# A change to a kernel

A Trainium2 kernel in raw Bass. Each change is traced through the code before it is run; then its result is given, and at the end why.

## The inputs

From the reference program:

~~~python
kernel_name = 'mk_gnn_preln_d4_gnn_r32_1e4fd7'
~~~

The reference program's inputs, by name, type and shape:

~~~text
x: float32 [3125, 256]
src: int32 [50000]
dst: int32 [50000]
edge_attr_64: float32 [50000, 64]
edge_weight: float32 [50000]
L1_gnn_Wq: float32 [256, 256]
L1_gnn_bq: float32 [256]
L1_gnn_Wk: float32 [256, 256]
L1_gnn_bk: float32 [256]
L1_gnn_Wv: float32 [256, 256]
L1_gnn_bv: float32 [256]
L1_gnn_We: float32 [256, 64]
L1_gnn_Wskip: float32 [256, 256]
L1_gnn_bskip: float32 [256]
L2_gnn_W0: float32 [256, 256]
L2_gnn_att_src0: float32 [1, 8, 32]
L2_gnn_att_dst0: float32 [1, 8, 32]
L2_gnn_b0: float32 [256]
L2_gnn_W1: float32 [64, 256]
L2_gnn_att_src1: float32 [1, 1, 64]
L2_gnn_att_dst1: float32 [1, 1, 64]
L2_gnn_b1: float32 [64]
L3_gnn_W: float32 [256, 256]
L3_gnn_W_e: float32 [64, 256]
L3_gnn_att_src: float32 [8, 32]
L3_gnn_att_dst: float32 [8, 32]
L3_gnn_att_edge: float32 [8, 32]
L3_gnn_bias: float32 [256]
L3_gnn_gamma: float32 [256]
L3_gnn_beta: float32 [256]
~~~

## The kernel

This version passes the check below. Parts that the changes do not touch are left out, as marked.

~~~python
from contextlib import ExitStack, contextmanager
import math
import numpy as np
import concourse.bass as bass
from concourse import mybir
F32 = mybir.dt.float32
I32 = mybir.dt.int32
BF16 = mybir.dt.bfloat16
ALU = mybir.AluOpType
ACT = mybir.ActivationFunctionType
AX = mybir.AxisListType
P = 125
N = 3125
ROWS = 128
NT = N // P
E = 50000
ET = E // P
D = 256
ED = 64
H = 8
# ... lines 21 to 27 left out
TC = ET // 4
BEYOND = 1e9
UB = 2
# ... lines 31 to 35 left out
    def __init__(self, eng, sem, base=0):
        self.eng, self.sem, self.base, self.n = eng, sem, base, 0
# ... lines 38 to 50 left out
        ph.sem = take
# ... lines 52 to 89 left out
                c.then(dve.tensor_scalar(con["after"][:], con["iota"][:, 0:128], con["part"][:, 0:1], None, ALU.is_gt))
def rotation_list_phase(nc, con, w_e, src_e, dst_e, fields, prefixes, ends):
    with phase(nc) as ph:
        sb = lambda n, s, d=F32: ph.enter_context(nc.sbuf_tensor(n, s, d))
        sem = lambda n: ph.sem(n)
        ident, after, ones = con["ident"], con["after"], con["ones"]
# ... lines 96 to 104 left out
        ps_t = ph.enter_context(nc.psum_tensor("l0_pst", [128, 512], F32))
# ... lines 106 to 110 left out
        with nc.Block() as block:
# ... lines 112 to 129 left out
            def _(pe):
# ... lines 131 to 135 left out
                for k in range(4):
                    to = ps_t[0:TC, k * P:(k + 1) * P]
                    pe.matmul(to, ver[:, k * TC:(k + 1) * TC], after[0:P, 0:P], start=True, stop=False)
                    pe.matmul(to, ver[:, k * TC:(k + 1) * TC], ident[0:P, 0:P], start=False, stop=False)
                    mm = pe.matmul(to, off[:, k * TC:(k + 1) * TC], ones[0:1, 0:P], start=False, stop=True)
# ... lines 141 to 209 left out
def rotation_phase(nc, con, fields_of, prefixes, ends, MT, later_loads):
    with phase(nc) as ph:
        sb = lambda n, s, d=F32: ph.enter_context(nc.sbuf_tensor(n, s, d))
        sem = lambda n: ph.sem(n)
        ident, after, iota, iota1, part = (con[k] for k in ("ident", "after", "iota", "iota1", "part"))
# ... lines 215 to 240 left out
        psum = lambda n, w=512: ph.enter_context(nc.psum_tensor(n, [128, w], F32))
# ... lines 242 to 264 left out
        with nc.Block() as block:
            @block.sync
            def _(sp):
                for to, at, brought in later_loads:
                    sp.dma_start(to, at).then_inc(brought, 16)
            @block.gpsimd
            def _(pool):
                STEPS_OF = 3
                def seek(m, q):
# ... lines 274 to 277 left out
                    for u in U:
                        pool.indirect_dma_start(out=prefix[:, q, u, :], out_offset=None, in_=prefixes,
                                                in_offset=bass.IndirectOffsetOnAxis(ap=coli[:, q, u:u + 1], axis=0)).then_inc(found[q], 32 // UB)
                def fetch(m, q):
# ... lines 282 to 289 left out
                    for u in U:
                        pool.indirect_dma_start(out=got[:, q, u, :], out_offset=None, in_=fields_of,
                                                in_offset=bass.IndirectOffsetOnAxis(ap=at[:, q, u:u + 1], axis=0)).then_inc(loaded[q], 32 // UB)
# ... lines 293 to 601 left out
PAIR = 2
USED = (ET // PAIR + NT - 1) * PAIR
# ... lines 604 to 610 left out
G = 4
GP = G // PAIR
# ... lines 613 to 620 left out
RUN = 16
CHUNKS = STEPS // RUN
assert RUN * H == 128 and RUN == STAIRS * PAIR
# ... lines 624 to 627 left out
def graph_work(nc, ph, con, g, src2, dst2, dst_e, live, targets, a, w):
    sb = lambda n, s, d=F32: ph.enter_context(nc.sbuf_tensor(n, s, d))
    sem = lambda n: ph.sem(n)
    ident, ones, part = con["ident"], con["ones"], con["part"]
    B = NT - 1
    lasti, lastf, lt = sb("g_lasti", [B, ET], I32), sb("g_lastf", [B, ET]), sb("g_lt", [B, ET // PAIR])
# ... lines 634 to 648 left out
    folded, dv, iot, loaded, compared, counted, kset, gathered, turned = (
        sem(f"g_{n}") for n in ("folded", "dve", "iota", "loaded", "compared", "counted", "kset", "gathered", "turned"))
    lived, written, divided, brought, nextset, ended, padded = (
        sem(f"g_{n}") for n in ("lived", "written", "divided", "brought", "nextset", "ended", "padded"))
    class work:
        @staticmethod
        def sync(sp):
            sp.dma_start(lasti[:], dst_e[P - 1:P, :].to_broadcast([B, ET])).then_inc(loaded, 16)
            for to, at in loads:
                sp.dma_start(to, at).then_inc(brought, 16)
# ... lines 659 to 671 left out
        def gpsimd(pool):
            pool.iota(stepi[:].rearrange("b (i j) -> b i j", j=PAIR), [[1, STEPS // PAIR], [0, PAIR]], base=0, channel_multiplier=0).then_inc(iot, 1)
            pool.memset(g["srcs"][:], 0).then_inc(padded, 1)
            pool.wait_ge(kset, 1)
            for j in range(4):
                for k, table in enumerate((src2, dst2)):
                    pool.indirect_dma_start(out=got[:, k, j, :], out_offset=None, in_=table,
                                            in_offset=bass.IndirectOffsetOnAxis(ap=kidx[:, j:j + 1], axis=0)).then_inc(gathered, 16)
# ... lines 680 to 696 left out
        def compare(dve, c):
# ... lines 698 to 703 left out
            c.then(dve.tensor_scalar(lt[:], lastf[:, PAIR - 1::PAIR], cut[:, 0:1], None, ALU.is_lt))
            c.then(dve.tensor_reduce(cut[:, 1:2], lt[:], AX.X, ALU.add))
            c.then(dve.tensor_scalar(cut[:, 2:3], cut[:, 1:2], float(ET // PAIR - 1), part[0:B, 0:1], ALU.min, ALU.add))
            dve.tensor_scalar(comp[:], stepf[:], cut[:, 2:3], None, ALU.is_gt).then_inc(compared, 1)
        @staticmethod
        def choose(dve, c):
            dve.wait_ge(counted, 1)
            c.then(dve.tensor_copy(tcol[:], ps_c))
            c.then(dve.tensor_scalar(kcol[:], tcol[:], -float(PAIR), None, ALU.mult))
# ... lines 713 to 719 left out
        def stairs(dve, c):
            tg = trow[:].rearrange("a (r j) -> a r j", j=PAIR * STAIRS)[:, :, ::PAIR]
# ... lines 722 to 728 left out
        def fold(dve, c):
# ... lines 730 to 732 left out
            for name, s, d in (("l2", "l2s", "l2d"), ("l3", "l3s", "l3d")):
                for half in range(2):
                    for j, v in enumerate((s, d)):
                        jobs.append((w[name][:, half, 0:D], att[v][:], w[name][:, half, D + j * H:D + (j + 1) * H], 128))
# ... lines 737 to 743 left out
        def live(dve, c):
            dve.wait_ge(gathered, 128)
# ... lines 746 to 769 left out
def dense_phase(nc, con, layer, X, acc, ntab, weight, width, bias, tables, base=None, settle=False, loads=(), graph=None, borders=None):
    U = 5
    GROUPS = NT // U
    with phase(nc) as ph:
        sb = lambda n, s, d=F32: ph.enter_context(nc.sbuf_tensor(f"d{layer}_{n}", s, d))
        sem = lambda n: ph.sem(f"d{layer}_{n}")
# ... lines 776 to 784 left out
        ps_t = [ph.enter_context(nc.psum_tensor(f"d{layer}_pst{b}", [128, 512], F32)) for b in range(2)]
# ... lines 786 to 807 left out
        with nc.Block() as block:
# ... lines 809 to 939 left out
            def _(act):
# ... lines 941 to 946 left out
                def copied(i, u):
                    act.wait_ge(tset, i * U + u + 1)
                    act.copy(ht[:, u], ps_t[u % 2][:, 0:2 * P].rearrange("p (a m) -> p a m", a=2)).then_inc(tcopied, 1)
                def body(i):
# ... lines 951 to 957 left out
                    copied(i, 0)
                    copied(i, 1)
                    if not last(i):
                        root(i + 1)
                    for u in range(2, U):
                        copied(i, u)
# ... lines 964 to 997 left out
                    if work and i == 3:
                        work.turn(pe)
                if work:
                    work.count(pe)
                run(pe, body)
            if stores:
                @block.sync
                def _(sp):
                    for to, at in loads:
                        sp.dma_start(to, at).then_inc(brought, 16)
                    if borders:
                        around = bass.AP(live.tensor, live.offset, [[P, RUN], [RUN * P, CHUNKS], [1, P + 2]])
                        for h in range(H):
                            sp.dma_start(near[h:128 - H + h + 1:H], around).then_inc(nearset, 16)
                        for k in range(2):
                            ends = bass.AP(live.tensor, live.offset + k, [[RUN * P, CHUNKS], [P, RUN + 1], [1, 1]])
                            sp.dma_start(sides[:, k].rearrange("c (s x) -> c s x", x=1), ends, allow_slow_non_contiguous=True).then_inc(sideset, 16)
                    def body(i):
                        for u in range(U):
                            n = i * U + u
                            if layer == 1:
                                sp.wait_ge(lined, n + 1)
                                sp.dma_start(tables[0][bass.ds(n * P, P), 0:D], stage[:, u, D:2 * D]).then_inc(stored[u], 16)
                                sp.dma_start(tables[0][bass.ds(n * P, P), D:D + MW], moved[:, u, :]).then_inc(stored[u], 16)
                            else:
                                sp.wait_ge(evac, n + 1)
                                sp.dma_start(tables[0][bass.ds(n * P, P), :], stage[:, u, :]).then_inc(stored[u], 16)
                    peeled(sp, GROUPS, body)
                    if borders:
                        sp.wait_ge(flagged, 3)
                        sp.dma_start(flags, flag[:].rearrange("q c a e -> q (c a e)")).then_inc(marked, 16)
                        sp.wait_ge(laned, 4)
                        for k in range(2):
                            sp.dma_start(lanes[k:k + 1].rearrange("o (c h s) -> (o c) h s", h=H, s=LANE), lane[:, k].unsqueeze(1).to_broadcast([CHUNKS, H, LANE])).then_inc(marked, 16)
                        sp.wait_ge(marked, 48)
                    for u in range(U):
                        sp.wait_ge(stored[u], 16 * stores * GROUPS)
                    if loads:
                        sp.wait_ge(brought, 16 * len(loads))
def load_stairs(eng, g, at):
    return eng.value_load(g["stairs"][0:1, bass.ds(at, 1)], min_val=0, max_val=(1 << 24) - 1)
def behind(word, j):
    return (word >> FIELD_AT[j]) & ((1 << j.bit_length()) - 1)
def node_tiles(nc, word, b):
    first = word & 31
    tiles = [first + behind(word, j) if j else first for j in range(b * GP, b * GP + GP)]
    return [nc.s_assert_within(t, 0, NT - 1, skip_runtime_bounds_check_because="a count of NT - 1 borders") for t in tiles]
def load_attributes(nc, sp, i, b, word, attr, attr_t, done):
    first = (i * STAIRS - (word & 31)) * (PAIR * P)
    for v in range(GP):
        j = b * GP + v
        edge = first + j * PAIR * P if j == 0 else first + j * PAIR * P - behind(word, j) * (PAIR * P)
        edge = nc.s_assert_within(edge, 0, E - PAIR * P, skip_runtime_bounds_check_because="the staircase stays inside the edge tiles")
        sp.dma_start(attr[v], attr_t[:, bass.ds(edge, PAIR * P)]).then_inc(done, 16)
def load_borders(sp, borders, lane, flag, c, h, done):
    sp.dma_start(lane[:, h], borders[0][:, bass.ds(c, 1), :].rearrange("(o a) c x -> o a (c x)", o=1)).then_inc(done[h], 16)
    sp.dma_start(flag[:, h].rearrange("q a e -> q (a e)"), borders[1][:, bass.ds(c, 1), :].rearrange("q c x -> q (c x)")).then_inc(done[h], 16)
def blend_phase(nc, con, g, acc, queries, table, targets, attr_t, we, we3, edge_parts, borders):
    B = RUN // G
    LEAD = B + B // 2
    SCALE = 1.0 / math.sqrt(C)
    WIDE = D + MW
    with phase(nc) as ph:
        sb = lambda n, s, d=F32: ph.enter_context(nc.sbuf_tensor(f"b_{n}", s, d))
        sem = lambda n: ph.sem(f"b_{n}")
        psum = lambda n, w: ph.enter_context(nc.psum_tensor(f"b_{n}", [128, w], F32))
        ident = con["ident"]
        istage = sb("istage", [ROWS, 2, RUN], I32)
        rows = sb("rows", [ROWS, 2, RUN, WIDE])
        places = sb("places", [P, 2, RUN * P], BF16)
        attr = sb("attr", [128, B, PAIR * P])
        split = sb("split", [128, GP, H])
        minus, unit = sb("minus", [128, 1]), sb("unit", [1, 1])
        hot_t, hot = sb("hot_t", [P, 2, G, P]), sb("hot", [P, 2, RUN, P])
        asked = sb("asked", [P, 2, G, D])
        score, gap, weight = sb("score", [P, 2, RUN, H]), sb("gap", [P, RUN, H]), sb("weight", [P, RUN, H])
        parts = sb("parts", [P, 2, RUN, H])
        head, tail = sb("head", [128, P]), sb("tail", [128, P])
        run, most = sb("run", [128, P]), sb("most", [128, P])
        init = sb("init", [128, 2])
        lane, flag = sb("lane", [1, 2, 2, H * LANE], BF16), sb("flag", [128, 2, 2, P], BF16)
        on, back = sb("on", [1, H, LANE]), sb("back", [1, H, LANE])
        lane_ends = sb("lane_ends", [1, 2 * (H * LANE + 1)])
        lane_on, lane_back = (lane_ends[:, a * H * LANE:(a + 1) * H * LANE].rearrange("o (h s) -> o h s", h=H) for a in range(2))
        lane_begins = lane_ends[:].rearrange("o (k x) -> o k x", k=2)[:, :, 0:H * LANE].rearrange("o k (h s) -> o k h s", h=H)[:, :, :, 0:RUN]
        begins = sb("begins", [1, 2, RUN, H])
        fade = sb("fade", [1, 3, H])
        ps_k = [psum(f"psk{b}", 512 * GP) for b in range(2)]
        ps_q, ps_t = psum("psq", 512), psum("pst", 512)
        ps_o = psum("pso", 512 * GP)
        peak_t = ps_t[:, 0:P]
        most_e = ps_t[0:P, 0:128]
        ends_row = ps_t[0:1, 128:384]
        ends = ends_row.rearrange("a (k s h) -> a k h s", k=2, h=H)
        starts = ps_t[:, 384:386]
        factor = ps_t[0:P, 392:392 + H]
        staged, setup, broad, hot_ts, hotset, keyed, askset, copied, used, multiplied, scored = (
            sem(n) for n in ("staged", "setup", "broad", "hot_t", "hot", "keyed", "askset", "copied", "used", "multiplied", "scored"))
        turned, scanned, rowed, carried, begun, colled, peaked, returned, fading, faded, factored, gapped, weighed = (
            sem(n) for n in ("turned", "scanned", "rowed", "carried", "begun", "colled", "peaked", "returned", "fading", "faded",
                             "factored", "gapped", "weighed"))
        distant, mset, summed, added, dv, rescaled = (sem(n) for n in ("distant", "mset", "summed", "added", "dve", "rescaled"))
        gathered = [sem(f"gathered{k}") for k in range(2 * B)]
        parted, lifted = sem("parted"), sem("lifted")
        attrset = [sem(f"attrset{b}") for b in range(B)]
        loaded, laned, kept = ([sem(f"{n}{k}") for k in range(2)] for n in ("loaded", "laned", "kept"))
        def halves(eng, body):
            body(0, 0)
            body(1, 1)
            with eng.Fori(1, CHUNKS // 2 - 1) as i:
                body(i * 2, 0)
                body(i * 2 + 1, 1)
            body(CHUNKS - 2, 0)
            body(CHUNKS - 1, 1)
        def spans(eng, body):
            body(-1, 1)
            halves(eng, body)
        def known(c, n):
            return isinstance(c, int) and c < n
        def ends_at(c, n):
            return isinstance(c, int) and c >= n
        def block_at(c, h, k):
            e = c + k // B
            return None if known(e, 0) or ends_at(e, CHUNKS) else (e, (h + k // B) % 2, k % B)
        with nc.Block() as block:
            @block.gpsimd
            def _(pool):
                def stage(c, h):
                    pool.tensor_copy(istage[:, h], g["srcs"][:, bass.ds(c * RUN, RUN)]).then_inc(staged, 1)
                def body(c, h):
                    pool_wait(pool, staged, c + 1)
                    for b in range(B):
                        if not known(c, 2):
                            pool_wait(pool, summed, (c - 2) * B + b + 1)
                        if b == B - 1 and not ends_at(c, CHUNKS - 1):
                            if not known(c, 1):
                                for k in range(B):
                                    pool.wait_ge(gathered[(1 - h) * B + k], (c - 1 - (1 - h)) * 8 * G + 16 * G)
                                pool.nop(nofuse=True)
                            stage(c + 1, 1 - h)
                        for u in range(G):
                            s = b * G + u
                            pool.indirect_dma_start(out=rows[:, h, s, :], out_offset=None, in_=table,
                                                    in_offset=bass.IndirectOffsetOnAxis(ap=istage[:, h, s:s + 1], axis=0)).then_inc(gathered[h * B + b], 16)
                stage(0, 0)
                halves(pool, body)
            @block.sync
            def _(sp):
                def keep(c, h):
                    sp.wait_ge(parted, (c + 1) * B)
                    sp.wait_ge(lifted, (c + 1) * B)
                    sp.dma_start(edge_parts[bass.ds(c, 1)].rearrange("a p x -> (a p) x"), parts[:, h].rearrange("p s h -> p (s h)")).then_inc(kept[h], 16)
                def body(c, h):
                    if not known(c, 2):
                        keep(c - 2, h)
                        sp.wait_ge(broad, (c - 1) * B)
                        sp.wait_ge(peaked, c - 1)
                        sp.nop(nofuse=True)
                    sp.dma_start(places[:, h], targets[:, bass.ds(c * (RUN * P), RUN * P)].to_broadcast([P, RUN * P])).then_inc(loaded[h], 16)
                    load_borders(sp, borders, lane, flag, c, h, laned)
                    word = load_stairs(sp, g, c)
                    for b in range(B):
# ... lines 1160 to 1162 left out
                        load_attributes(nc, sp, c, b, word, [attr[v * ED:(v + 1) * ED, b] for v in range(GP)], attr_t, attrset[b])
# ... lines 1164 to 1169 left out
            def _(act):
                def turn(c, h, b):
# ... lines 1172 to 1175 left out
                    if b >= 2 or not known(c, 1):
                        act.wait_ge(askset, (n - 1) * GP)
                    x = hot_t[:, k].rearrange("p u e -> p (u e)")
                    act.activation(x, places[:, h, b * G * P:(b + 1) * G * P], ACT.Abs, bias=minus[0:P, :]).then_inc(broad, 1)
                    act.wait_ge(broad, n + 1)
                    act.activation(x, x, ACT.Relu, scale=-1.0, bias=con["ones"][0:P, 0:1]).then_inc(hot_ts, 1)
                def spot(c, h, b):
                    n = c * B + b
                    if not known(c, 2):
                        act.wait_ge(summed, n - 2 * B + 1)
                    for u in range(G):
                        act.activation(hot[:, h, b * G + u, :], con["iota"][0:P, 0:P], ACT.Abs, scale=-1.0,
                                       bias=g["dstl"][:, bass.ds(n * G + u, 1)]).then_inc(distant, 1)
                    act.wait_ge(distant, (n + 1) * G)
                    x = hot[:, h, b * G:(b + 1) * G]
                    act.activation(x, x, ACT.Relu, scale=-1.0, bias=con["ones"][0:P, 0:1]).then_inc(hotset, 1)
                def ask(c, h, b, v):
                    n = c * B + b
                    if v == 0 and (b >= 2 or not known(c, 1)):
                        act.wait_ge(used, n - 1)
                    act.wait_ge(askset, n * GP + v + 1)
                    act.copy(asked[:, b % 2, v * PAIR:(v + 1) * PAIR].rearrange("p u d -> p (u d)"), ps_q[0:P, :]).then_inc(copied, 1)
                def body(c, h):
                    chain = not ends_at(c, CHUNKS - 1)
                    for b in range(B):
                        here, ahead, hence = (block_at(c, h, b + k) for k in (LEAD, LEAD + 1, 1))
                        if here:
                            ask(*here, 0)
                        if b == 0 and not known(c, 0):
                            act.wait_ge(gapped, c + 1)
                            act.activation(weight[:], gap[:], ACT.Exp, scale=SCALE).then_inc(weighed, 1)
                        if ahead:
                            turn(*ahead)
                        if here:
                            ask(*here, 1)
                        if b == B - 1 and chain:
                            act.wait_ge(fading, c + 2)
                            act.activation(fade[:, 1], fade[:, 0], ACT.Exp, scale=SCALE).then_inc(faded, 1)
                        if hence:
                            spot(*hence)
                act.wait_ge(setup, 2)
                turn(0, 0, 0)
                for b in range(LEAD - B):
                    ask(0, 0, b, 0)
                    turn(0, 0, b + 1)
                    ask(0, 0, b, 1)
                spans(act, body)
            @block.tensor
            def _(pe):
                def ask(c, h, b, v, word):
                    n = c * B + b
                    t = node_tiles(nc, word, b)[v]
                    if v == 0:
                        pe.wait_ge(hot_ts, n + 1)
                    if v or b or not known(c, 1):
                        pe.wait_ge(copied, n * GP + v)
                    q = queries[:, bass.ds(t, 1), :].rearrange("p a d -> p (a d)")
                    for w in range(PAIR):
                        mm = pe.matmul(ps_q[0:P, w * D:(w + 1) * D], hot_t[:, b % 2, v * PAIR + w, :], q, start=True, stop=True)
                    mm.then_inc(askset, 1)
                def keys(c, h, b, w):
                    n = c * B + b
                    if w == 0:
                        pe.wait_ge(attrset[b], c * 16 * GP + 16 * GP)
                        pe.wait_ge(gathered[h * B + b], (c - h) * 8 * G + 16 * G)
                        if b >= 2 or not known(c, 1):
                            pe.wait_ge(used, n - 1)
                    to = lambda u: ps_k[b % 2][0:P, u * D:(u + 1) * D]
                    for v in range(GP):
                        half = slice(v * ED, (v + 1) * ED)
                        pe.matmul(to(v * PAIR + w), attr[half, b, w * P:(w + 1) * P], we[half], start=True, stop=False)
                    for v in range(GP):
                        u = v * PAIR + w
                        mm = pe.matmul(to(u), ident[0:P, 0:P], rows[0:P, h, b * G + u, 0:D], start=False, stop=True)
                    if w == PAIR - 1:
                        mm.then_inc(keyed, 1)
                def part(c, h, b):
                    n = c * B + b
                    if b or not known(c, 1):
                        pe.wait_ge(lifted, n)
                    for w in range(PAIR):
                        at = MW + w * GP * H
                        mm = pe.matmul(ps_o[0:P, at:at + GP * H], attr[:, b, w * P:(w + 1) * P], split[:].rearrange("q v h -> q (v h)"), start=True, stop=True)
                    mm.then_inc(parted, 1)
                def total(c, h, b):
                    n = c * B + b
                    pe.wait_ge(hotset, n + 1)
                    pe.wait_ge(mset, n + 1)
                    for u in range(G):
                        at = u // PAIR * 512
                        mm = pe.matmul(ps_o[0:P, at:at + MW], hot[:, h, b * G + u, :], rows[0:P, h, b * G + u, D:WIDE],
                                       start=u % PAIR == 0, stop=u % PAIR == PAIR - 1)
                    mm.then_inc(summed, 1)
                def body(c, h):
                    chain = not ends_at(c, CHUNKS - 1)
                    words = [None if ends_at(c + k, CHUNKS) else load_stairs(pe, g, c + k) for k in (1, 2)]
                    for b in range(B):
                        here = block_at(c, h, b + LEAD)
                        word = words[(b + LEAD) // B - 1]
                        if here:
                            ask(*here, 0, word)
                            keys(*here, 0)
                        if b == B - 2 and chain:
                            pe.wait_ge(scored, (c + 2) * B)
                            pe.transpose(peak_t, score[:, 1 - h].rearrange("p s h -> p (s h)"), ident[0:P, 0:P]).then_inc(turned, 1)
                        if here:
                            ask(*here, 1, word)
                            keys(*here, 1)
                        if b == B - 1 and chain:
                            pe.wait_ge(begun, c + 2)
                            pe.matmul(starts[:, 0:1], begins[:, 0].rearrange("a s h -> a (s h)"), unit[:], start=True, stop=True)
                            pe.matmul(starts[:, 1:2], begins[:, 1].rearrange("a s h -> a (s h)"), unit[:], start=True, stop=True).then_inc(colled, 1)
                        if not known(c, 0) and (b or not known(c, 1)):
                            pe.wait_ge(added, (c * B + b) * GP)
                        if here:
                            part(*here)
                        if not known(c, 0):
                            total(c, h, b)
                        if b == B - 2 and chain:
                            pe.wait_ge(scanned, c + 2)
                            pe.transpose(ends_row[:, 0:128], head[:, P - 1:P], ident[:])
                            pe.transpose(ends_row[:, 128:256], tail[:, 0:1], ident[:]).then_inc(rowed, 1)
                        if b == B - 1 and chain:
                            pe.wait_ge(hotset, (c + 1) * B + 1)
                            pe.wait_ge(peaked, c + 2)
                            pe.matmul(factor, hot[0:1, 1 - h, 0, :], fade[:, 2], start=True, stop=True)
                            pe.transpose(most_e, most[:], ident[:]).then_inc(returned, 1)
                pe.wait_ge(setup, 2 + GP)
                word = load_stairs(pe, g, 0)
                for b in range(LEAD - B):
                    ask(0, 0, b, 0, word)
                    keys(0, 0, b, 0)
                    ask(0, 0, b, 1, word)
                    keys(0, 0, b, 1)
                    part(0, 0, b)
                spans(pe, body)
            @block.vector
            def _(dve):
                STEPS_OF = 8
                BEGUN = 5
                def offer(c, h, b):
                    n = c * B + b
                    dve.wait_ge(keyed, n + 1)
                    dve.wait_ge(copied, (n + 1) * GP)
                    mine = rows[0:P, h, b * G:(b + 1) * G]
                    k = ps_k[b % 2][0:P, :]
                    dve.tensor_tensor(mine[:, :, 0:D], k.rearrange("p (u d) -> p u d", u=G), asked[:, b % 2], ALU.mult).then_inc(multiplied, 1)
                    v = mine[:, :, D:].rearrange("p u (h c) -> p u h c", h=H)[:, :, :, 0:C]
                    dve.tensor_tensor(v, v, k.rearrange("p (u h c) -> p u h c", u=G, h=H), ALU.add).then_inc(used, 1)
                def judge(c, h, b):
                    n = c * B + b
                    dve.wait_ge(multiplied, n + 1)
                    products = rows[0:P, h, b * G:(b + 1) * G, 0:D].rearrange("p u (h c) -> p u h c", h=H)
                    dve.tensor_reduce(score[:, h, b * G:(b + 1) * G, :], products, AX.X, ALU.add).then_inc(scored, 1)
                def lift(c, h, b):
                    n = c * B + b
                    dve.wait_ge(parted, n + 1)
                    if b == 0 and not known(c, 2):
                        dve.wait_ge(kept[h], (c - h) * 8)
                    made = ps_o[0:P, MW:MW + G * H].rearrange("p (w v h) -> p w v h", w=PAIR, v=GP)
                    dve.tensor_copy(parts[:, h, b * G:(b + 1) * G].rearrange("p (v w) h -> p w v h", v=GP), made).then_inc(lifted, 1)
                def message(c, h, b):
                    n = c * B + b
                    dve.wait_ge(used, n + 1)
                    v = rows[0:P, h, b * G:(b + 1) * G, D:].rearrange("p u (h c) -> p u h c", h=H)
                    dve.tensor_tensor(v, v, weight[:, b * G:(b + 1) * G].unsqueeze(3).to_broadcast([P, G, H, HW]), ALU.mult).then_inc(mset, 1)
                def add(c, h, b, word, v):
                    n = c * B + b
                    t = node_tiles(nc, word, b)[v]
                    if v == 0:
                        if b == 0:
                            dve.wait_ge(rescaled, c + 1)
                        dve.wait_ge(summed, n + 1)
                    else:
                        dve.wait_ge(added, n * GP + v)
                    row = acc[:, bass.ds(t, 1), 0:MW].rearrange("p a d -> p (a d)")
                    dve.tensor_tensor(row, row, ps_o[0:P, v * 512:v * 512 + MW], ALU.add).then_inc(added, 1)
                def body(c, h):
                    chain = not ends_at(c, CHUNKS - 1)
                    e = c + 1
                    k = Tally(dve, dv, e * STEPS_OF + BEGUN)
                    opens, closes = flag[:, 1 - h, 0], flag[:, 1 - h, 1]
                    past = None if known(c, 1) else load_stairs(dve, g, c - 1)
                    now = None if known(c, 0) else load_stairs(dve, g, c)
                    for b in range(B):
                        here, kept_back, last = (block_at(c, h, b + x) for x in (LEAD, LEAD - 1, -1))
                        if last:
                            add(*last, past if b == 0 else now, 0)
                        if kept_back:
                            lift(*kept_back)
                        if last:
                            add(*last, past if b == 0 else now, 1)
                        if not known(c, 0):
                            if b == 0:
                                first = nc.s_assert_within(now & 31, 0, NT - 1, skip_runtime_bounds_check_because="a count of NT - 1 borders")
                                old = acc[:, bass.ds(first, 1), 0:MW].rearrange("p a (h c) -> p (a h) c", h=H)
                                dve.wait_ge(returned, c + 1)
                                if not known(c, 1):
                                    dve.wait_ge(added, c * B * GP)
                                dve.scalar_tensor_tensor(old, factor.unsqueeze(2).to_broadcast([P, H, HW]), 1.0, old, ALU.add, ALU.mult).then_inc(rescaled, 1)
                                dve.wait_ge(weighed, c + 1)
                            message(c, h, b)
                        if b == B - 2 and chain:
                            dve.wait_ge(turned, e + 1)
                            dve.wait_ge(laned[1 - h], (e - (1 - h)) * 16 + 32)
                            dve.tensor_tensor_scan(head[:], opens, peak_t, -BIG, ALU.add, ALU.max)
                            dve.tensor_tensor_scan(tail[:, ::-1], closes, peak_t[:, ::-1], -BIG, ALU.add, ALU.max).then_inc(scanned, 1)
                        if b == B - 1 and chain:
                            dve.wait_ge(colled, e + 1)
                            k.then(dve.tensor_copy(init[:], starts))
                            k.then(dve.tensor_tensor_scan(run[:], opens, peak_t, init[:, 0:1], ALU.add, ALU.max))
                            dve.wait_ge(faded, e + 1)
                            dve.tensor_scalar(fade[:, 2], fade[:, 1], -1.0, None, ALU.add).then_inc(factored, 1)
                            dve.wait_ge(factored, e + 1)
# ... lines 1390 to 1415 left out
                dve.tensor_scalar(minus[:], con["part"][:, 0:1], -1.0, None, ALU.mult).then_inc(setup, 1)
                dve.memset(unit[:], 1.0).then_inc(setup, 1)
# ... lines 1418 to 1423 left out
                for v in range(GP):
                    dve.tensor_copy(split[v * ED:(v + 1) * ED, v], we3[v * ED:(v + 1) * ED]).then_inc(setup, 1)
# ... lines 1426 to 1434 left out
def attend_phase(nc, con, g, layer, acc, ntab, table, targets, borders, edge_parts=None):
# ... lines 1436 to 1438 left out
    B = RUN // G
    RING = 3
    LEAD = 2 * B
    assert CHUNKS % RING == 1
    with phase(nc) as ph:
        sb = lambda n, s, d=F32: ph.enter_context(nc.sbuf_tensor(f"t{layer}_{n}", s, d))
        sem = lambda n: ph.sem(f"t{layer}_{n}")
        psum = lambda n, w: ph.enter_context(nc.psum_tensor(f"t{layer}_{n}", [128, w], F32))
        ident = con["ident"]
        istage = sb("istage", [ROWS, RING, RUN], I32)
# ... lines 1449 to 1451 left out
        hot_t, hot = sb("hot_t", [P, 2, G, P]), sb("hot", [P, RING, RUN, P])
# ... lines 1453 to 1463 left out
        lane_begins = lane_ends[:].rearrange("o (k x) -> o k x", k=2)[:, :, 0:H * LANE].rearrange("o k (h s) -> o k h s", h=H)[:, :, :, 0:RUN]
        begins = sb("begins", [1, 2, RUN, H])
        lane, flag = sb("lane", [1, RING, 2, H * LANE], BF16), sb("flag", [128, RING, 2, P], BF16)
        fade, held = sb("fade", [1, 3, H]), sb("held", [P, H])
        ps_s, ps_t, ps_m = psum("pss", 512), psum("pst", 512), psum("psm", 512)
        ps_o = [psum(f"pso{k}", 512 * GP) for k in range(2)]
        expanded = ps_s[0:P, 0:RUN * nw].rearrange("p (s d) -> p s d", d=nw)
        peak_t = ps_t[:, 0:P]
        most_e = ps_t[0:P, 0:128]
        ends_row = ps_t[0:1, 128:384]
        ends = ends_row.rearrange("a (k s h) -> a k h s", k=2, h=H)
        starts = ps_t[:, 384:386]
        factor = ps_t[0:P, 392:392 + H]
        weight = ps_m[0:P, 0:RUN * H].rearrange("p (s h) -> p s h", h=H)
        staged, setup, broad, hot_ts, expandset, distant, hotset = (
            sem(n) for n in ("staged", "setup", "broad", "hot_t", "expanded", "distant", "hot"))
        scored, turned, scanned, rowed, carried, colled, peaked, returned, fading, faded, factored, gapped, weighed, looped = (
            sem(n) for n in ("scored", "turned", "scanned", "rowed", "carried", "colled", "peaked", "returned", "fading", "faded",
                             "factored", "gapped", "weighed", "looped"))
        mset, summed, added, dv, rescaled, begun, holding = (sem(n) for n in ("mset", "summed", "added", "dve", "rescaled", "begun", "holding"))
        gathered = [sem(f"gathered{k}") for k in range(RING * B)]
        loaded, laned, partset = ([sem(f"{n}{k}") for k in range(RING)] for n in ("loaded", "laned", "partset"))
        def rounds(eng, body):
            for r in range(RING):
                body(r, r, 0)
            with eng.Fori(1, CHUNKS // RING - 1) as i:
                for r in range(RING):
                    body(i * RING + r, r, i)
            for c in range(CHUNKS - RING - 1, CHUNKS):
                body(c, c % RING, c // RING)
        def spans(eng, body):
            body(-2, RING - 2, -1)
            body(-1, RING - 1, -1)
            rounds(eng, body)
        def known(c, n):
            return isinstance(c, int) and c < n
        def ends_at(c, n):
            return isinstance(c, int) and c >= n
        def later(c, r, i, k):
            return c + k, (r + k) % RING, i + (r + k) // RING
        def block_at(c, r, i, k):
            e = later(c, r, i, k // B)
            return None if known(e[0], 0) or ends_at(e[0], CHUNKS) else (*e, k % B)
        with nc.Block() as block:
            @block.gpsimd
            def _(pool):
                def stage(c, r, i):
                    if not known(c, RING):
                        for k in range(B):
                            pool.wait_ge(gathered[r * B + k], i * (16 * G))
                        pool.nop(nofuse=True)
                    pool.tensor_copy(istage[:, r], g["srcs"][:, bass.ds(c * RUN, RUN)]).then_inc(staged, 1)
                def body(c, r, i):
                    pool_wait(pool, staged, c + 1)
                    for b in range(B):
                        if not known(c, RING):
                            pool_wait(pool, summed, (c - RING) * B + b + 1)
                        if b == B - 1 and not ends_at(c, CHUNKS - 1):
                            stage(*later(c, r, i, 1))
                        for u in range(G):
                            s = b * G + u
                            pool.indirect_dma_start(out=rows[:, r, s, :], out_offset=None, in_=table,
                                                    in_offset=bass.IndirectOffsetOnAxis(ap=istage[:, r, s:s + 1], axis=0)).then_inc(gathered[r * B + b], 16)
                stage(0, 0, 0)
                rounds(pool, body)
            @block.sync
            def _(sp):
                def body(c, r, i):
                    if not known(c, RING):
                        sp.wait_ge(broad, (c - RING + 1) * B)
                        sp.nop(nofuse=True)
                    sp.dma_start(places[:, r], targets[:, bass.ds(c * (RUN * P), RUN * P)].to_broadcast([P, RUN * P])).then_inc(loaded[r], 16)
                    if not known(c, RING):
                        sp.wait_ge(peaked, c - RING + 1)
                        sp.nop(nofuse=True)
                    load_borders(sp, borders, lane, flag, c, r, laned)
                    if edge_parts is not None:
                        sp.dma_start(parts[:, r].rearrange("p s h -> p (s h)"), edge_parts[bass.ds(c, 1)].rearrange("a p x -> (a p) x")).then_inc(partset[r], 16)
                rounds(sp, body)
            @block.scalar
            def _(act):
                def turn(c, r, i, b):
                    n = c * B + b
                    if b == 0:
                        act.wait_ge(loaded[r], i * 16 + 16)
                    if b >= 2 or not known(c, 1):
                        act.wait_ge(expandset, n - 1)
                    x = hot_t[:, b % 2].rearrange("p u e -> p (u e)")
                    act.activation(x, places[:, r, b * G * P:(b + 1) * G * P], ACT.Abs, bias=minus[0:P, :]).then_inc(broad, 1)
                    act.wait_ge(broad, n + 1)
                    act.activation(x, x, ACT.Relu, scale=-1.0, bias=con["ones"][0:P, 0:1]).then_inc(hot_ts, 1)
                def spot(c, r, i, b):
                    n = c * B + b
                    if not known(c, RING):
                        act.wait_ge(summed, n - RING * B + 1)
                    for u in range(G):
                        act.activation(hot[:, r, b * G + u, :], con["iota"][0:P, 0:P], ACT.Abs, scale=-1.0,
                                       bias=g["dstl"][:, bass.ds(n * G + u, 1)]).then_inc(distant, 1)
                    act.wait_ge(distant, (n + 1) * G)
                    x = hot[:, r, b * G:(b + 1) * G]
                    act.activation(x, x, ACT.Relu, scale=-1.0, bias=con["ones"][0:P, 0:1]).then_inc(hotset, 1)
                def body(c, r, i):
                    chain = not known(c, -1) and not ends_at(c, CHUNKS - 1)
                    for b in range(B):
                        ahead, hence = (block_at(c, r, i, b + k) for k in (LEAD + 1, 2))
                        if b == 2 and chain:
                            act.wait_ge(fading, c + 2)
                            act.activation(fade[:, 1], fade[:, 0], ACT.Exp).then_inc(faded, 1)
                        if ahead:
                            turn(*ahead)
                        if b == 3 and chain:
                            act.wait_ge(gapped, c + 2)
                            act.activation(weight, gap[:, 0], ACT.Exp).then_inc(weighed, 1)
                            if own:
                                act.activation(loopw[:], gap[:, 1], ACT.Exp).then_inc(weighed, 1)
                        if hence:
                            spot(*hence)
                act.wait_ge(setup, 2)
                turn(0, 0, 0, 0)
                spans(act, body)
            @block.tensor
            def _(pe):
                def expand(c, r, i, b, word):
                    n = c * B + b
                    ts = node_tiles(nc, word, b)
                    pe.wait_ge(hot_ts, n + 1)
                    if b == 0 and not known(c, 1):
                        pe.wait_ge(scored, c)
                    for u in range(G):
                        mm = pe.matmul(expanded[:, b * G + u], hot_t[:, b % 2, u, :],
                                       ntab[:, bass.ds(ts[u // PAIR], 1), 0:nw].rearrange("p a d -> p (a d)"), start=True, stop=True)
                    mm.then_inc(expandset, 1)
                def total(c, r, i, b):
                    n = c * B + b
                    pe.wait_ge(hotset, n + 1)
# ... lines 1599 to 1603 left out
                    for u in range(G):
                        at = u // PAIR * 512
                        mm = pe.matmul(ps_o[b % 2][0:P, at:at + mw], hot[:, r, b * G + u, :], rows[0:P, r, b * G + u, 0:mw],
                                       start=u % PAIR == 0, stop=u % PAIR == PAIR - 1)
                    mm.then_inc(summed, 1)
                def body(c, r, i):
# ... lines 1610 to 1612 left out
                    for b in range(B):
                        if chain and b == 0:
                            pe.wait_ge(scored, c + 2)
# ... lines 1616 to 1624 left out
                        if chain and b == 3:
                            pe.wait_ge(hotset, (c + 1) * B + 1)
                            pe.wait_ge(peaked, c + 2)
                            pe.matmul(factor, hot[0:1, (r + 1) % RING, 0, :], fade[:, 2], start=True, stop=True)
# ... lines 1629 to 1633 left out
                pe.wait_ge(setup, 2)
                spans(pe, body)
            @block.vector
            def _(dve):
# ... lines 1638 to 1652 left out
                def rate(c, r, i):
                    k = Tally(dve, dv, c * STEPS_OF + BEGUN)
                    for b in range(B):
                        dve.wait_ge(gathered[r * B + b], i * (16 * G) + 16 * G)
# ... lines 1657 to 1666 left out
                    if own:
                        k.then(leaky)
                        dve.tensor_tensor(peak[:], score[:], loop[:], ALU.max).then_inc(scored, 1)
                    else:
                        leaky.then_inc(scored, 1)
# ... lines 1672 to 1738 left out
                dve.tensor_scalar(minus[:], con["part"][:, 0:1], -1.0, None, ALU.mult).then_inc(setup, 1)
                dve.memset(unit[:], 1.0).then_inc(setup, 1)
# ... lines 1741 to 1752 left out
        sem = lambda n: ph.sem(f"e_{n}")
# ... lines 1754 to 1816 left out
        sem = lambda n: ph.sem(f"f_{n}")
# ... lines 1818 to 1940 left out
def kernel(**inp):
# ... lines 1942 to 1947 left out
    host = {
# ... lines 1949 to 1951 left out
        "w1": np.concatenate([inp[f"L1_gnn_W{k}"].T for k in ("q", "k", "v", "skip")], axis=1),
        "b1": np.concatenate([row(inp[f"L1_gnn_b{k}"]) for k in ("q", "k", "v", "skip")], axis=1),
# ... lines 1954 to 1968 left out
~~~

## The check

Each version is built for the chip and then run in the instruction-level simulator with its race detector on. The run must end, and the outputs must be finite and agree with the reference within bounds. A version can fail by a data race, a semaphore race, a deadlock, NaN or inf, wrong values, a read of memory that it has not written, or a refusal by the build. The simulator fills memory that was never written with NaN and refuses most reads of bytes that still belong to an earlier tile.

## Change 1, to the kernel above

~~~diff
--- before.py
+++ after.py
@@ -1523,7 +1523,7 @@
                         for u in range(G):
                             s = b * G + u
                             pool.indirect_dma_start(out=rows[:, r, s, :], out_offset=None, in_=table,
-                                                    in_offset=bass.IndirectOffsetOnAxis(ap=istage[:, r, s:s + 1], axis=0)).then_inc(gathered[r * B + b], 16)
+                                                    in_offset=bass.IndirectOffsetOnAxis(ap=istage[:, r, s:s + 1], axis=0), compute_op=mybir.AluOpType.add).then_inc(gathered[r * B + b], 16)
                 stage(0, 0, 0)
                 rounds(pool, body)
             @block.sync
~~~

### Trace

1. The diff has one hunk. In `attend_phase`, gpsimd `body`, the indirect gather into `rows[:, r, s, :]` gains `compute_op=mybir.AluOpType.add`. It touches `rows`, the DRAM `table`, the index tile `istage[:, r, s:s + 1]`, and the semaphores `gathered[r * B + b]`. Shapes, counts and increments stay as they were.

2. What the operand changes. Without it, each gather overwrites the 128 rows of `rows[:, r, s, :]`. With it, the DMA reads its destination, adds the fetched row and writes the sum back. The Trainium skill's DMA page says accumulate during DMA is allowed on SWDGE only, and gpsimd is that path, so the issuing engine is legal. That page also treats accumulate-add with indirect DMA as an existing form, direct or indirect. Whether the builder refuses an add on the gather side is not settled by a printed line; nothing shown forbids it.

3. Sizes. `RUN = 16`, `G = 4`, so `B = 4`, `RING = 3`. `CHUNKS % RING == 1` is asserted. `rows` has RING slots of 16 steps. Its allocation falls in the left-out lines 1449 to 1451; the use `rows[0:P, r, b * G + u, 0:mw]` shows its layout.

4. First trip, c = 0, r = 0, b = 0. `stage(0, 0, 0)` copies indices to `istage[:, 0]`; `pool_wait(pool, staged, 1)` passes; `known(0, RING)` is true, so no wait on `summed`. The four gathers target `rows[:, 0, 0..3, :]`. Who wrote those bytes before? Printed engines in this phase: sync writes `places`, `lane`, `flag`, `parts`; scalar writes `hot_t`, `hot`, `fade`, `weight`, `loopw`; tensor writes PSUM. The printed vector setup lines write `minus` and `unit`. Could a hidden vector line zero `rows`? In the passing code the gather overwrites all 128 partitions, so no zeroing was needed, and the first gathers wait on nothing but `staged`, so such a memset would race with them. The destination is therefore unwritten under this name on first use, and the accumulate reads it.

5. Consequence of that read. Memory never written is NaN. If an earlier phase's tensor sat at that address, its bytes would instead be the addend. `phase(nc)` allocates tensors per phase and releases them, and earlier phases (`rotation_phase`, `dense_phase`, `blend_phase`) ran in the same SBUF. So old contents may be finite fp32, or BF16 or I32 bits read as F32. Raw `sbuf_tensor` allocations carry no tile ownership as pool slots do, so stale bytes of an earlier phase are likely readable and finite.

6. Middle trip, c = 3, r = 0, b = 0. `pool_wait(pool, summed, (3 - 3) * 4 + 0 + 1)` waits for 1, so `total(0, 0, 0, 0)` has finished reading. Then the gather adds onto chunk 0's rows, which hold gathered values and whatever message scaling the vector engine did. The new contents are row(3) plus chunk 0 leftovers. Every later chunk accumulates again, up to c = CHUNKS - 1. Scores and messages of chunk 3 onward are wrong even with a zero start.

7. Is the extra read a new race? It reads the same bytes the write already covered. Previous writers of slot r, such as the gathers of c - 3 and vector's message product, precede `summed`: `total` must follow the product and the gathers by its left-out waits, or the passing gather's write would already race with them. Within one c each step s has its own `rows[:, r, s, :]`, so two accumulates never share bytes. The skill's warning about accumulates beside another access is met by the `summed` wait. Duplicate indices in `istage` repeat the source, not the destination, so that rule is not involved.

8. Semaphores. Each gather still increments `gathered[r * B + b]` by 16, four per trip, and `rate` waits `i * (16 * G) + 16 * G`: 64 at i = 0, 128 at i = 1. No count moves, so nothing hangs.

9. Could growth reach inf? Leftovers enter the scores and then `ACT.Exp` of `gap`, a difference from a running peak, which bounds the exponent for finite scores. Stale words with arbitrary bits, or unwritten space, could give NaN or inf.

10. Weighing. Certain on every schedule is the sum of stale contents with each gathered row, from slot reuse at c = 3 onward. Wrong finite values is the expected result, since earlier phases filled much of SBUF. NaN from space no phase wrote is the main rival, met at c = 0; a refusal of the operand by the builder is the lesser one.

Verdict before the run: it gives wrong values (chance of passing: 2 in 100).

### Result

The version read memory that it had not written, or went out of bounds.

~~~text
RuntimeError: Attempt to read data for sbuf tensor t2_rows (id: 181) accessed memory that's potentially conflicting with
  - b_rows (line 1061, 
~~~

## Trying a fix

Step 4 found it: the accumulate reads an unwritten destination. That is t2_rows (id: 181), while b_rows (line 1061) names blend_phase's tensor in those bytes; the message is cut there. Step 6 shows why every reuse of a slot needs zeros too.

~~~diff
--- before.py
+++ after.py
@@ -1483,4 +1483,5 @@
         mset, summed, added, dv, rescaled, begun, holding = (sem(n) for n in ("mset", "summed", "added", "dve", "rescaled", "begun", "holding"))
         gathered = [sem(f"gathered{k}") for k in range(RING * B)]
+        cleared = sem("cleared")
         loaded, laned, partset = ([sem(f"{n}{k}") for k in range(RING)] for n in ("loaded", "laned", "partset"))
         def rounds(eng, body):
@@ -1521,4 +1522,6 @@
                         if b == B - 1 and not ends_at(c, CHUNKS - 1):
                             stage(*later(c, r, i, 1))
+                        pool.memset(rows[:, r, b * G:(b + 1) * G, :], 0.0).then_inc(cleared, 1)
+                        pool_wait(pool, cleared, c * B + b + 1)
                         for u in range(G):
                             s = b * G + u
~~~

Each block of G steps is zeroed after its `summed` wait, and the wait for `c * B + b + 1` orders the four accumulates after the memset, so each sum equals the gathered row. No SBUF is added. The new risks are one more semaphore, twelve more computed waits in the pool loop, and a left-out line that touches `rows`. They look small, since the memset covers the bytes the passing gather wrote. Chance of passing: 85 in 100.

The patched version passed the check.

The run confirms that zeroing before each accumulate ends the refusal and keeps the values within bounds; the patched version was not run on a chip. The patch cures the fault and keeps `compute_op`, at the price of holding each block's gathers behind a memset on the same engine. Only the memset and its wait together were tested, not either alone. The printed code shows no other accumulating gather to mend.

## Why change 1 failed

The Trainium skill's DMA page says that an accumulate reads its destination and writes it later, so the destination must first hold the value to be added to, here zeros. Before the change, each slot's first access in the phase was an overwriting gather.

A chip would give wrong values. It has no such check, and the add would put whatever earlier phases left in those bytes into the gathered rows; from chunk 3 on, slot reuse would add what the chunk three before left there.

The trace in hindsight. The trace found the cause in step 4, then lost the class in step 5: "Raw `sbuf_tensor` allocations carry no tile ownership as pool slots do, so stale bytes of an earlier phase are likely readable and finite." That was assumed. The stated check refuses most reads of bytes that still belong to an earlier tile, and the message applies this to raw tensors. `with phase(nc) as ph` and `ph.enter_context(nc.sbuf_tensor(...))` showed the reuse of space.

Step 10 then ranked wrong values first, "from slot reuse at c = 3 onward", although step 4 had an earlier event at c = 0. A refused stale read was not listed as a class of its own. The arithmetic of steps 6 and 8 holds. Step 6 also pointed to what the patched version supplies: zeros on every reuse of a slot, not just on its first use.

To carry over. When an overwriting DMA is turned into an accumulating one, treat its destination as read, and find who wrote those bytes under that name before the first trip and before each reuse; in this simulator most stale reads of an earlier phase's raw tensor are refused before any value is compared.
